# A change to a kernel

A Trainium2 kernel in raw Bass. Each change is traced through the code before it is run; then its result is given, and at the end why.

## The inputs

The reference program's inputs, by name, type and shape:

~~~text
x: float32 [64, 32, 256]
ctx_1024: float32 [64, 257, 256]
L0_xattn_Wk: float32 [256, 256]
L0_xattn_Wv: float32 [256, 256]
L0_xattn_bv: float32 [256]
L0_xattn_Wq: float32 [256, 256]
L0_xattn_bq: float32 [256]
L0_xattn_Wo: float32 [256, 256]
L0_xattn_bo: float32 [256]
L0_attn_w_qkv: float32 [256, 3072]
L0_attn_w_gate: float32 [256, 1024]
L0_attn_w_out: float32 [1024, 256]
L0_ffn_gate_w: float32 [8, 256]
L0_ffn_w1: float32 [8, 1024, 256]
L0_ffn_w2: float32 [8, 256, 1024]
L0_ffn_w3: float32 [8, 1024, 256]
~~~

## The kernel

This version passes the check below. Parts that the changes do not touch are left out, as marked.

~~~python
from contextlib import ExitStack
import numpy as np
import concourse.bass as bass
from concourse import mybir
F32 = mybir.dt.float32
F32R = mybir.dt.float32r
I32 = mybir.dt.int32
U32 = mybir.dt.uint32
ALU = mybir.AluOpType
ACT = mybir.ActivationFunctionType
AX = mybir.AxisListType
P = 128
B, T, D = 64, 32, 256
S = 257
DC = D // P
BT = P // T
NT = B // BT
KC = S // P
H, HD = 16, 64
HF = H * HD
FC = HF // P
E, HID = 8, 1024
HC = HID // P
TOP = 2
SLOT_TILES = (TOP * NT * P + E * (P - 1)) // P
SLOTS = SLOT_TILES * P
MAXT = NT
LN_EPS = 1e-5
DEN_EPS = 1e-6
C_ID = 0
C_MASK = C_ID + P
C_TWOS = C_MASK + T
C_LOW = C_TWOS + P
C_ONES = C_LOW + P
C_BATCH = C_ONES + P
C_IOTA = C_BATCH + BT
C_STEP = C_IOTA + E
C_TILE = C_STEP + MAXT
C_I128 = C_TILE + SLOT_TILES
# ... lines 40 to 46 stand in the diff
    c[:, C_ID:C_ID + P] = p[:, None] == p[None, :]
    c[:, C_MASK:C_MASK + T] = p[:, None] % T <= np.arange(T)[None, :]
    c[:, C_TWOS:C_TWOS + P] = 2.0 * (p[:, None] // T == p[None, :] // T)
    c[:, C_LOW:C_LOW + P] = p[:, None] < p[None, :]
    c[:, C_ONES:C_ONES + P] = 1.0
    c[:, C_BATCH:C_BATCH + BT] = p[:, None] // T == np.arange(BT)[None, :]
    c[:, C_IOTA:C_IOTA + E] = np.arange(E)
    c[:, C_STEP:C_STEP + MAXT] = P * np.arange(MAXT)
    c[:, C_TILE:C_TILE + SLOT_TILES] = np.arange(SLOT_TILES)
    c[:, C_I128:C_I128 + P] = p[None, :]
# ... lines 57 to 62 stand in the diff
        return
    eng.wait_ge(sem, value)
def skewed(eng, step, first, lo, hi, last):
    for t in range(first, lo):
        step(t, t % 2)
    with eng.Fori(0, (hi - lo) // 2) as i:
        for u in range(2):
            step(lo + 2 * i + u, (lo + u) % 2)
    for t in range(hi, last):
        step(t, t % 2)
def valid(t, n):
    return not isinstance(t, int) or 0 <= t < n
# ... lines 75 to 77 left out
def build(nc, ctx, a, out):
    BASE = 16512
    TOP_ADDR = 229344
    EXP_BYTES = 2 * DC * HID * 4
    W13_AT = TOP_ADDR - E * EXP_BYTES
    EARLY = 2
    LATE_AT = W13_AT + EARLY * EXP_BYTES
    slab = ctx.enter_context(nc.sbuf_tensor("slab", [P, (TOP_ADDR - BASE) // 4], F32))
    at = {"low": BASE, "late": LATE_AT}
    def place(name, shape, dtype=F32, where="low"):
        n = 4
        for d in shape[1:]:
            n *= d
        t = nc.alloc_sbuf_tensor_at(name, shape, dtype, offset=at[where])
        at[where] += (n + 31) // 32 * 32
        return t
    con = place("con", [P, C_END])
    bn6 = [place(f"bn6_{i}", [P, NT, 6]) for i in range(3)]
# ... lines 96 to 98 left out
    sq = place("sq", [P, NT])
    eps = place("eps", [P, 1])
    tile_e = place("tile_e", [P, SLOT_TILES], I32)
    slot_row = place("slot_row", [P, SLOT_TILES], I32)
    slot_w = place("slot_w", [P, SLOT_TILES])
    experts_at = at["low"]
    x_all = place("x_all", [P, NT, D])
    gw = place("gw", [P, DC, E])
# ... lines 107 to 110 left out
    ident = con[:, C_ID:C_ID + P]
    ones = con[:, C_ONES:C_ONES + P]
# ... lines 113 to 132 left out
    bias = place("bias", [P, D])
# ... lines 134 to 138 left out
    rs = place("rs", [P, 2, 1])
# ... lines 140 to 149 left out
    att = place("att", [P, 2, FC, 2, T], where="late")
    den = place("den", [P, 2, FC * 2 * T], where="late")
    neg = place("neg", [P, 2, 512], where="late")
    ex = place("ex", [P, 2, 512], where="late")
# ... lines 154 to 201 stand in the diff
    w_hi = place("w_hi", [P, 6, PC], F32R)
    w_lo = place("w_lo", [P, 6, PC], F32R)
# ... lines 204 to 212 left out
    ps = ctx.enter_context(nc.psum_tensor("ps", [P, 8, 512], F32))
    xn_d = nc.dram_tensor("xn_d", ((NT + 1) * P, D), F32, kind="Internal").ap()
    def sem(name):
        return ctx.enter_context(nc.semaphore(name))
    l_con, l_wx, l_wo, l_z = (sem(n) for n in ("l_con", "l_wx", "l_wo", "l_z"))
    XQ = 4
# ... lines 219 to 222 left out
    l_w13 = sem("l_w13")
    s_st, s_var, s_part, s_sqrt, s_rstd, s_bvb, s_mm, s_ev, s_zero, s_split_hi, s_split_lo = (
        sem(n) for n in ("s_st", "s_var", "s_part", "s_sqrt", "s_rstd", "s_bvb", "s_mm", "s_ev", "s_zero", "s_split_hi", "s_split_lo"))
    (x_ln, x_tr, x_xnT, x_qk, x_qkT, x_sc, x_max, x_nmax, x_exp, x_plast, x_pt, x_pT, x_pv, x_norm, x_ct, x_cT,
     x_out, x_bias, x_x1, x_bn) = (sem("x_" + n) for n in (
         "ln", "tr", "xnT", "qk", "qkT", "sc", "max", "nmax", "exp", "plast", "pt", "pT", "pv", "norm", "ct", "cT",
         "out", "bias", "x1", "bn"))
    (a_ln, a_tr, a_hi, a_lo, a_qk, a_neg, a_e, a_qku, a_gt, a_gtu, a_v, a_vu, a_sc, a_att, a_den, a_de, a_rec, a_norm,
     a_num, a_o, a_y, a_x2, a_bn) = (sem("a_" + n) for n in (
# ... lines 232 to 240 stand in the diff
     f_st) = (sem("f_" + n) for n in (
         "xs", "xtr", "xh", "xl", "up", "dn", "uhi", "ulo", "dhi", "dlo", "silu", "h", "t", "hh", "hl",
         "y", "st"))
    f_w2 = [sem("f_w2a"), sem("f_w2b")]
# ... lines 245 to 247 left out
    def _(sp):
        for buf, name in ((wq, "Wq"), (wk, "Wk"), (wv, "Wv"), (wo, "WoT")):
            sp.dma_start(buf[:, :, :], a[name].rearrange("(c p) n -> p c n", p=P)).then_inc(l_wx, 16)
# ... lines 251 to 268 left out
        sp.dma_start(w_out[:, :, :], a["w_out"].rearrange("(c p) n -> p c n", p=P)).then_inc(l_wo, 16)
        sp.dma_start(gw[:, :, :], a["gate"].rearrange("(c p) n -> p c n", p=P)).then_inc(l_wo, 16)
# ... lines 271 to 274 left out
                load(X_LO + 2 * i + u, u)
        for t in range(X_HI, NT):
# ... lines 277 to 300 stand in the diff
                wait(sp, f_dlo, 2 * (t - 1) + c + 1)
                sp.dma_start(w2_sb[:, c * HC // 2:(c + 1) * HC // 2, :].rearrange("p c d -> p (c d)"),
                             a["w2"][bass.ds(e, 1), :, c * HC // 2 * D:(c + 1) * HC // 2 * D].rearrange("e p n -> (e p) n")).then_inc(f_w2[c], 16)
        sp.wait_ge(r_done, 1)
# ... lines 305 to 307 left out
        sp.wait_ge(f_st, 16 * SLOT_TILES)
    @block.gpsimd
    def _(pool):
# ... lines 311 to 317 left out
        with pool.Fori(0, NT // 2) as i:
            for p in range(2):
# ... lines 320 to 322 left out
                pool.tensor_tensor(row, row, bias[:, :], ALU.add).then_inc(x_bias, 1)
                pool.wait_ge(l_stage[p], 16 * i + 16)
                pool.tensor_copy(hi_all[:, bass.ds(t * SW, SW)], stage[:, p, :]).then_inc(s_split_hi, 1)
# ... lines 326 to 340 stand in the diff
            pool.wait_ge(f_y, t + 1)
            wait(pool, f_st, 16 * t)
            pool.indirect_dma_start(out, bass.IndirectOffsetOnAxis(slot_row[:, t:t + 1], 0), y_sb[:, :], None,
                                    compute_op=ALU.add).then_inc(f_st, 16)
# ... lines 345 to 350 left out
    def _(pe):
# ... lines 352 to 357 left out
        for dc in range(DC):
# ... lines 359 to 362 left out
        for dc in range(DC):
# ... lines 364 to 367 left out
        for dc in range(DC):
# ... lines 369 to 377 left out
        def tr(t, p):
# ... lines 379 to 451 left out
        NR = NT // 2
# ... lines 453 to 462 left out
        def across(bank, f):
            for half in range(2):
                cols = slice(f + half * P, f + (half + 1) * P)
                for dc in range(DC):
                    m = mm3(ps[:, bank, half * 2 * P:(half + 1) * 2 * P], wa_hi[:, dc, cols], wa_lo[:, dc, cols],
                            xT_hi[:, dc, :], xT_lo[:, dc, :], dc == 0, dc == DC - 1)
# ... lines 469 to 481 stand in the diff
            for j in range(2):
                n = 2 * s + j
# ... lines 484 to 489 left out
        def a_scores(r, s):
            wait(pe, a_qku, 8 * r + 8)
            wait(pe, a_o, 8 * r)
            for c in range(FC):
                for b in range(BT):
                    tok = slice(s * P + b * T, s * P + (b + 1) * T)
                    for h in range(2):
                        rows = slice(h * HD, (h + 1) * HD)
# ... lines 498 to 507 left out
        def a_nums(r, s):
            wait(pe, a_norm, 2 * r + s + 1)
# ... lines 510 to 515 stand in the diff
                        rows = slice(b * T, (b + 1) * T)
                        m = pe.matmul(ps[h * HD:(h + 1) * HD, 4 + b, (s * FC + c) * T:(s * FC + c + 1) * T],
                                      v_sb[rows, s, (2 * c + h) * HD:(2 * c + h + 1) * HD], att[rows, s, c, h, :],
                                      start=True, stop=True, tile_position=(b * T, h * HD))
            m.then_inc(a_num, 1)
        def a_proj(r, u, s):
# ... lines 522 to 524 left out
            rows = slice(s * P, (s + 1) * P)
            for c in range(FC):
                m = mm3(ps[:, 6, s * D:(s + 1) * D], goh[:, c, rows], gol[:, u, c, rows], w_out_hi[:, c, :], w_out_lo[:, c, :],
# ... lines 528 to 533 stand in the diff
                wait(pe, a_lo, r + 1)
                a_qks(r, range(0, 2))
# ... lines 536 to 543 stand in the diff
                if now:
                    a_values(r, s)
            a_trs(r + 1)
# ... lines 547 to 585 stand in the diff
            wait(pe, f_xs, 16 * (t + 1))
            wait(pe, f_xl, t)
            for dc in range(DC):
# ... lines 589 to 602 left out
        def down(t):
# ... lines 604 to 607 left out
            for c in range(HC):
                half_ = c // (HC // 2)
# ... lines 610 to 637 left out
    def _(act):
# ... lines 639 to 646 left out
        def deviation(n):
            act.wait_ge(s_var, n + 1)
            act.activation(rstd[n][:, :], rstd[n][:, :], ACT.Sqrt, bias=eps[:, 0:1]).then_inc(s_sqrt, 1)
# ... lines 650 to 692 left out
        NR = NT // 2
# ... lines 694 to 699 left out
        def elu_parts(r, ns):
            for n in ns:
                wait(act, a_qk, 8 * r + n + 1)
                wait(act, a_e, 8 * r + n - 1)
                act.activation(neg[:, n % 2, :], ps[:, n % 4, :], ACT.Relu, scale=-1.0).then_inc(a_neg, 1)
                wait(act, a_neg, 8 * r + n + 1)
                wait(act, a_qku, 8 * r + n - 1)
                act.activation(ex[:, n % 2, :], neg[:, n % 2, :], ACT.Exp, scale=-1.0).then_inc(a_e, 1)
# ... lines 708 to 716 left out
        def gated_hi(r, u, s):
            wait(act, a_o, 8 * r + 4 * s + 4)
            wait(act, a_y, r)
            rows = slice(s * P, (s + 1) * P)
            for k in range(2):
                cs = slice(4 * k, 4 * k + 4)
                act.activation(goh[:, cs, rows], goT[:, u, cs, rows], ACT.Copy).then_inc(a_gh, 1)
        def den_ev(r):
# ... lines 725 to 738 stand in the diff
                    act.activation(goT[:, u, 2 * n:2 * n + 2, :].rearrange("p c n -> p (c n)"), ps[:, n, :], ACT.Tanh,
                                   scale=0.5).then_inc(a_gtu, 1)
            for s in range(2):
                if before:
                    gated_hi(r - 1, 1 - u, s)
                if now:
                    for j in range(2):
                        wait(act, a_v, 4 * r + 2 * s + j + 1)
                        wait(act, a_num, 2 * (r - 1) + s + 1)
                        act.activation(v_sb[:, s, j * 512:(j + 1) * 512], ps[:, 2 * s + j, :], ACT.Copy).then_inc(a_vu, 1)
# ... lines 749 to 765 stand in the diff
            for c in cs:
                wait(act, f_up, 4 * (t - 1) + c + 1)
                act.activation(w_hi[:, c, :].rearrange("p (c n) -> p c n", c=DC),
                               w13[:, bass.ds(e, 1), c % 2, :, c // 2 * 512:(c // 2 + 1) * 512].rearrange("p a c n -> p (a c) n"),
                               ACT.Copy).then_inc(f_uhi, 1)
# ... lines 771 to 801 left out
        def expert(t):
            return act.value_load(tile_e[0:1, bass.ds(t, 1)], min_val=0, max_val=E - 1) if valid(t, SLOT_TILES) else None
        def fstep(t):
# ... lines 805 to 810 left out
            up_hi(t + 1, (3,), e)
# ... lines 812 to 818 stand in the diff
        x_hi(0)
# ... lines 820 to 826 left out
    def _(dve):
        def row(t):
            return x_all[:, bass.ds(t, 1), :].rearrange("p a d -> p (a d)")
        def stats_of(t, n, done):
            dve.bn_stats(bn6[n][:, bass.ds(t, 1), :].rearrange("p a d -> p (a d)"), row(t)).then_inc(done, 1)
        def variance(n, done):
            even, odd = (lambda k: bn6[n][:, :, k]), (lambda k: bn6[n][:, :, 3 + k])
            dve.wait_ge(done, NT)
            dve.tensor_tensor(mean[n][:, :], even(1), odd(1), ALU.add).then_inc(s_part, 1)
            dve.tensor_tensor(half[:, :], even(1), odd(1), ALU.subtract).then_inc(s_part, 1)
            dve.tensor_tensor(rstd[n][:, :], even(2), odd(2), ALU.add).then_inc(s_part, 1)
            dve.wait_ge(s_part, 7 * n + 3)
            dve.tensor_scalar(mean[n][:, :], mean[n][:, :], 0.5, None, ALU.mult).then_inc(s_part, 1)
            dve.tensor_scalar(half[:, :], half[:, :], 0.5, None, ALU.mult).then_inc(s_part, 1)
            dve.wait_ge(s_part, 7 * n + 5)
            dve.tensor_tensor(sq[:, :], half[:, :], half[:, :], ALU.mult).then_inc(s_part, 1)
            dve.tensor_scalar(rstd[n][:, :], rstd[n][:, :], 1.0 / D, None, ALU.mult).then_inc(s_part, 1)
            dve.wait_ge(s_part, 7 * n + 7)
            dve.tensor_tensor(rstd[n][:, :], rstd[n][:, :], sq[:, :], ALU.add).then_inc(s_var, 1)
            dve.wait_ge(s_sqrt, n + 1)
            dve.reciprocal(rstd[n][:, :], rstd[n][:, :]).then_inc(s_rstd, 1)
            dve.wait_ge(s_rstd, n + 1)
        def normed(dst, t, n, done):
            dve.tensor_scalar(dst, row(t), mean[n][:, bass.ds(t, 1)], rstd[n][:, bass.ds(t, 1)],
                              ALU.subtract, ALU.mult).then_inc(done, 1)
# ... lines 852 to 861 left out
        def ln(t, p):
# ... lines 863 to 905 left out
        NR = NT // 2
# ... lines 907 to 924 left out
        def elu(r, n):
# ... lines 926 to 929 left out
            dst = kT if n % 2 else qT
            dve.scalar_tensor_tensor(dst[:, n // 2 * 2:n // 2 * 2 + 2, :].rearrange("p c n -> p (c n)"), ps[:, n % 4, :], 0.0,
                                     ex[:, n % 2, :], ALU.max, ALU.add).then_inc(a_qku, 1)
        def recip(r, k):
            if not valid(r, NR):
                return
# ... lines 936 to 946 stand in the diff
                g = goT[:, u, :, s * P + b * T:s * P + (b + 1) * T]
                num = ps[:, 4 + b, s * FC * T:(s + 1) * FC * T].rearrange("p (c t) -> p c t", t=T)
                dve.scalar_tensor_tensor(g, g, 1.0, num, ALU.add, ALU.mult).then_inc(a_o, 1)
        def pair(t, n):
            return t[:, 2 * n:2 * n + 2, :].rearrange("p c n -> p (c n)")
        def gated_lo(r, u, s):
            rows = slice(s * P, (s + 1) * P)
            for k in range(2):
                cs = slice(4 * k, 4 * k + 4)
                wait(dve, a_gh, 4 * r + 2 * s + k + 1)
                dve.tensor_tensor(gol[:, u, cs, rows], goT[:, u, cs, rows], goh[:, cs, rows].bitcast(F32),
                                  ALU.subtract).then_inc(a_gl, 1)
        def w_out_lows():
            for n in range(4):
                dve.wait_ge(a_wh, n + 1)
                dve.tensor_tensor(pair(w_out_lo, n), pair(w_out, n), pair(goh, n).bitcast(F32),
                                  ALU.subtract).then_inc(a_wl, 1)
        def x2(r):
# ... lines 965 to 970 stand in the diff
                masks(r - 1)
            elu(r, 0)
# ... lines 973 to 979 stand in the diff
            elu(r, 5)
            elu(r, 6)
# ... lines 982 to 1006 stand in the diff
                return
            for c in cs:
                wait(dve, f_uhi, 4 * t + c + 1)
                dve.tensor_tensor(w_lo[:, c, :].rearrange("p (c n) -> p c n", c=DC),
                                  w13[:, bass.ds(e, 1), c % 2, :, c // 2 * 512:(c // 2 + 1) * 512].rearrange("p a c n -> p (a c) n"),
# ... lines 1012 to 1069 stand in the diff
            cur = 1 - cur
        end = tiles[cur]
        link(dve.tensor_tensor(cmp2[:, :, :], con[:, C_TILE:C_TILE + SLOT_TILES].rearrange("p (t a) -> p t a", a=1).to_broadcast([P, SLOT_TILES, E]),
# ... lines 1073 to 1113 stand in the diff
            for c in range(2):
                wait(dve, f_dhi, 2 * t + c + 1)
                src = w2_sb[:, c * HC // 2:(c + 1) * HC // 2, :].rearrange("p c d -> p (c d)")
                dve.tensor_tensor(w_lo[:, 4 + c, :], src, w_hi[:, 4 + c, :].bitcast(F32), ALU.subtract).then_inc(f_dlo, 1)
# ... lines 1118 to 1136 left out
        def fstep(t):
# ... lines 1138 to 1141 left out
            up_lo(t + 1, (2,), e)
            x_lo(t + 1)
            up_lo(t + 1, (3,), e)
# ... lines 1145 to 1150 stand in the diff
            fstep(t)
        for t in range(SLOT_TILES - 1, SLOT_TILES + 1):
# ... lines 1153 to 1186 left out
~~~

## The check

Each version is built for the chip and then run in the instruction-level simulator with its race detector on. The run must end, and the outputs must be finite and agree with the reference within bounds. A version can fail by a data race, a semaphore race, a deadlock, NaN or inf, wrong values, a read of memory that it has not written, or a refusal by the build. The simulator fills memory that was never written with NaN and refuses most reads of bytes that still belong to an earlier tile.

## Change 1, to the kernel above

~~~diff
--- before.py
+++ after.py
@@ -40,7 +40,10 @@
 C_ID1 = C_I128 + P
 C_SPARE1 = C_ID1 + NT
 C_EPS2 = C_SPARE1 + 1
-C_END = C_EPS2 + 1
+C_OWNER = C_EPS2 + 1
+C_LOCAL = C_OWNER + E
+C_END = C_LOCAL + 1
+assert E * MAXT == P
 def constants():
     c = np.zeros((P, C_END), np.float32)
     p = np.arange(P)
@@ -57,6 +60,8 @@
     c[:, C_ID1:C_ID1 + NT] = p[:, None] + P * np.arange(NT)[None, :] + 1
     c[:, C_SPARE1] = p + NT * P + 1
     c[:, C_EPS2] = 2.0 * DEN_EPS
+    c[:, C_OWNER:C_OWNER + E] = p[:, None] // MAXT == np.arange(E)[None, :]
+    c[:, C_LOCAL] = p % MAXT
     return c
 def wait(eng, sem, value):
     if isinstance(value, int) and value <= 0:
@@ -154,48 +159,60 @@
     w_out_lo = place("w_out_lo", [P, FC, D], F32R, "late")
     goh = place("goh", [P, FC, 2 * P], F32R, "late")
     assert at["late"] <= TOP_ADDR - 2 * DC * 4 * HF * 4
+    final_at = at["low"]
     qT = place("qT", [P, FC, 2 * P])
     kT = place("kT", [P, FC, 2 * P])
     xT_hi = place("xT_hi", [P, DC, 2 * P], F32R)
     xT_lo = place("xT_lo", [P, DC, 2 * P], F32R)
     v_sb = place("v_sb", [P, 2, HF])
-    gol = nc.alloc_sbuf_tensor_at("gol", [P, 2, FC, 2 * P], F32R, offset=at["low"])
-    goT = place("goT", [P, 2, FC, 2 * P])
+    gol = nc.alloc_sbuf_tensor_at("gol", [P, 2, FC, 2 * P], F32R, offset=W13_AT)
+    goT = nc.alloc_sbuf_tensor_at("goT", [P, 2, FC, 2 * P], F32, offset=W13_AT)
     xn2 = place("xn2", [P, 2, D])
+    PC = 1024
+    xn3 = place("xn3", [P, 2, 2, D])
+    xT3 = place("xT3", [P, DC, 2 * P])
+    mean3 = place("mean3", [P, 2])
+    dif3 = place("dif3", [P, 2])
+    sum3 = place("sum3", [P, 2])
+    sq3 = place("sq3", [P, 2])
+    rstd3 = place("rstd3", [P, 2])
+    shift3 = place("shift3", [P, 2])
+    sc = place("sc", [P, 2, E])
+    m8 = place("m8", [P, 2, 8])
+    i8 = place("i8", [P, 2, 8], U32)
+    pick = place("pick", [P, 2, TOP])
+    chosen = place("chosen", [P, 2 * TOP, E])
+    both = place("both", [P, 2, E])
+    count = place("count", [P, NT + 1, E])
+    dv = place("dv", [P, 2])
+    e1 = place("e1", [P, 2])
+    e1p = place("e1p", [P, 2])
+    top_w = place("top_w", [P, 2, TOP])
+    w_h = place("w_h", [P, 2 * TOP], F32R)
+    w_l = place("w_l", [P, 2 * TOP], F32R)
+    prod = place("prod", [P, 2 * TOP, E])
+    rank = place("rank", [P, 2 * TOP])
+    pos = place("pos", [P, 2 * TOP], I32)
+    pos_tile = place("pos_tile", [P, 2 * TOP], I32)
+    pos_in = place("pos_in", [P, 2 * TOP], I32)
+    tilef = place("tilef", [P, 2 * TOP])
+    inf = place("inf", [P, 2 * TOP])
+    vtile = place("vtile", [P, 2 * TOP])
+    in_tile = place("in_tile", [P, 2 * TOP, P], F32R)
+    in_slot = place("in_slot", [P, 2 * TOP, P])
+    what = place("what", [P, 2 * TOP, 3, P], F32R)
+    table = place("table", [P, 3, P])
+    tiles = [place(f"tiles{i}", [P, 4 + E]) for i in range(2)]
     assert at["low"] <= W13_AT, (at, W13_AT)
-    PC = 1024
-    at["low"] = experts_at + 10 * PC * 4
-    at["late"] = LATE_AT
-    xn3 = place("xn3", [P, NT, D], where="late")
-    assert at["late"] <= LATE_AT + EXP_BYTES
-    xT3 = place("xT3", [P, 2, DC, P])
-    IN_SLOTS = 4
-    sc = place("sc", [P, NT, E])
-    m8 = place("m8", [P, NT, 8])
-    i8 = place("i8", [P, NT, 8], U32)
-    i8f = place("i8f", [P, NT, 8])
-    first = place("first", [P, NT, E])
-    second = place("second", [P, NT, E])
-    both = place("both", [P, NT, E])
-    scan = [place(f"scan{i}", [P, NT + 8, E]) for i in range(2)]
+    at["low"] = final_at
     cmp = place("cmp", [P, E, MAXT])
-    tiles = [place(f"tiles{i}", [P, 4 + E]) for i in range(2)]
-    slot = place("slot", [P, NT, E])
-    prod = place("prod", [P, NT, E])
-    posf = place("posf", [P, TOP * NT])
-    pos = place("pos", [P, TOP * NT], I32)
-    pos_tile = place("pos_tile", [P, TOP * NT], I32)
-    pos_in = place("pos_in", [P, TOP * NT], I32)
-    tilef = place("tilef", [P, TOP * NT])
-    inf = place("inf", [P, TOP * NT])
-    top_w = place("top_w", [P, TOP, NT])
+    own = place("own", [P, 2, E])
+    first = place("first", [P, 2])
+    goal = place("goal", [P, 1])
+    real = place("real", [P, 1])
+    sel = place("sel", [P, SLOT_TILES])
     cmp2 = place("cmp2", [P, SLOT_TILES, E])
     tef = place("tef", [P, SLOT_TILES])
-    dv = place("dv", [P, NT])
-    e1 = place("e1", [P, NT])
-    in_tile = place("in_tile", [P, TOP * NT, SLOT_TILES])
-    what = place("what", [P, TOP * NT, 2, SLOT_TILES])
-    in_slot = place("in_slot", [P, IN_SLOTS, 4, P])
     spare = place("spare", [P, SLOT_TILES])
     assert at["low"] <= W13_AT, (at, W13_AT)
     at["low"] = experts_at
@@ -232,9 +249,12 @@
          "ln", "tr", "hi", "lo", "qk", "neg", "e", "qk_used", "gate", "gate_used", "v", "v_used", "sc", "att", "den",
          "de", "rec", "norm", "num", "o", "y", "x2", "bn"))
     a_gh, a_gl, a_wh, a_wl, a_wr = (sem("a_" + n) for n in ("gate_hi", "gate_lo", "w_out_hi", "w_out_lo", "w_out_round"))
-    g_ln, g_tr, g_xT, g_mm, g_sc, g_max, g_idx, r_step, r_d, r_e1, r_sum, r_in, r_tab, r_map, r_done = (
-        sem(n) for n in ("g_ln", "g_tr", "g_xT", "g_mm", "g_sc", "g_max", "g_idx", "r_step", "r_d", "r_e1",
-                         "r_sum", "r_in", "r_tab", "r_map", "r_done"))
+    (g_part, g_var, g_sq, g_rs, g_ln, g_tr, g_xT, g_mm, g_sc, g_max, g_idx, g_pick, g_dv, g_e1, g_both, g_rank, g_rk, g_w,
+     g_pos, g_what, g_tab, g_acc) = (sem("g_" + n) for n in (
+         "part", "var", "sq", "rs", "ln", "tr", "xT", "mm", "sc", "max", "idx", "pick", "dv", "e1", "both", "rank", "rank_used",
+         "w", "pos", "what", "tab", "acc"))
+    g_wp, g_pp, g_zero = sem("g_w_part"), sem("g_pos_part"), sem("g_zero")
+    r_step, r_sum, r_sel, r_tab, r_map, r_done = (sem("r_" + n) for n in ("step", "sum", "sel", "tab", "map", "done"))
     g_keep = sem("g_keep")
     o_init = sem("o_init")
     (f_xs, f_xtr, f_xh, f_xl, f_up, f_dn, f_uhi, f_ulo, f_dhi, f_dlo, f_silu, f_h, f_t, f_hh, f_hl, f_y,
@@ -277,24 +297,14 @@
             load(t, t % 2)
         def load_expert(e):
             sp.dma_start(w13[:, e, :, :, :].rearrange("p w c h -> p (w c h)"), a["w13"][e, :, :]).then_inc(l_w13, 16)
-        for e in range(EARLY):
-            load_expert(e)
+        load_expert(1)
         sp.wait_ge(a_v, 4 * NT // 2)
         for e in range(E // 2, E):
             load_expert(e)
         sp.wait_ge(a_num, NT)
         sp.wait_ge(a_y, NT // 2)
-        for e in range(EARLY + 1, E // 2):
+        for e in (0, 2, 3):
             load_expert(e)
-        sp.wait_ge(a_x2, NT // 2)
-        sp.dma_start(out[0:NT * P, :].rearrange("(t p) d -> p t d", p=P), x_all[:, :, :]).then_inc(o_init, 16)
-        for q in range(XQ):
-            sp.wait_ge(g_ln, (q + 1) * NT // XQ)
-            ts = slice(q * NT // XQ, (q + 1) * NT // XQ)
-            sp.dma_start(xn_d[ts.start * P:ts.stop * P, :].rearrange("(t p) d -> p t d", p=P), xn3[:, ts, :]).then_inc(g_keep, 16)
-        sp.wait_ge(g_keep, 16 * XQ)
-        sp.wait_ge(g_tr, NT)
-        load_expert(EARLY)
         def load_w2(t):
             e = sp.value_load(tile_e[0:1, bass.ds(t, 1)], min_val=0, max_val=E - 1)
             for c in range(2):
@@ -326,15 +336,21 @@
                 pool.wait_ge(s_split_hi, t + 1)
                 pool.tensor_tensor(lo_all[:, bass.ds(t * SW, SW)], stage[:, p, :],
                                    hi_all[:, bass.ds(t * SW, SW)].bitcast(F32), ALU.subtract).then_inc(s_split_lo, 1)
+        for r in range(NT // 2):
+            rows = slice(2 * r * P, (2 * r + 2) * P)
+            pool.wait_ge(a_x2, r + 1)
+            pool.dma_start(out[rows, :].rearrange("(t p) d -> p t d", p=P), x_all[:, 2 * r:2 * r + 2, :]).then_inc(o_init, 16)
+            pool.wait_ge(g_ln, 2 * r + 2)
+            pool.dma_start(xn_d[rows, :].rearrange("(t p) d -> p t d", p=P), xn3[:, r % 2, :, :]).then_inc(g_keep, 16)
         def gather(t):
             if not valid(t, SLOT_TILES):
                 return
             wait(pool, f_xtr, t)
             pool.indirect_dma_start(xs_sb[:, :], None, xn_d, bass.IndirectOffsetOnAxis(slot_row[:, t:t + 1], 0)).then_inc(f_xs, 16)
         pool.wait_ge(l_z, 32)
-        pool.wait_ge(o_init, 16)
+        pool.wait_ge(o_init, 16 * NT // 2)
         pool.wait_ge(r_done, 1)
-        pool.wait_ge(g_keep, 16 * XQ)
+        pool.wait_ge(g_keep, 16 * NT // 2)
         def scatter(t):
             if not valid(t, SLOT_TILES):
                 return
@@ -469,13 +485,15 @@
             return m
         def a_qks(r, ns):
             for n in ns:
+                if n == 1:
+                    wait(pe, g_rk, 2 * (r - 2))
                 if n < 4:
                     wait(pe, a_vu, 4 * (r - 1) + n + 1)
                 else:
                     wait(pe, a_qku, 8 * r + n - 3)
                 across(n % 4, (n % 2) * HF + (n // 2) * 2 * P).then_inc(a_qk, 1)
-        def a_gates(r):
-            for n in range(4):
+        def a_gates(r, ns):
+            for n in ns:
                 wait(pe, a_qku, 8 * r + n + 5)
                 across(n, 3 * HF + n * 2 * P).then_inc(a_gt, 1)
         def a_values(r, s):
@@ -510,6 +528,9 @@
             wait(pe, a_x2, r)
             wait(pe, a_vu, 4 * r + 4)
             wait(pe, a_o, 8 * r + 4 * s)
+            wait(pe, g_xT, r)
+            wait(pe, g_sc, r)
+            wait(pe, g_acc, r - 1)
             for c in range(FC):
                 for h in range(2):
                     for b in range(BT):
@@ -528,6 +549,42 @@
                         c == 0, c == FC - 1)
             if s == 1:
                 m.then_inc(a_y, 1)
+        def g_trs(r, u):
+            if not valid(r, NR):
+                return
+            wait(pe, g_ln, 2 * r + 2)
+            for dc in range(DC):
+                for s in range(2):
+                    m = pe.transpose(ps[:, 6, dc * 2 * P + s * P:dc * 2 * P + (s + 1) * P],
+                                     xn3[:, u, s, dc * P:(dc + 1) * P], ident)
+            m.then_inc(g_tr, 1)
+        def g_logits(r):
+            if not valid(r, NR):
+                return
+            wait(pe, g_xT, r + 1)
+            wait(pe, a_de, min(2 * r + 4, NT))
+            for s in range(2):
+                for dc in range(DC):
+                    m = pe.matmul(ps[:, 5, s * E:(s + 1) * E], xT3[:, dc, s * P:(s + 1) * P], gw[:, dc, :],
+                                  start=dc == 0, stop=dc == DC - 1)
+            m.then_inc(g_mm, 1)
+        def g_ranks(r):
+            if not valid(r, NR):
+                return
+            wait(pe, g_both, r + 1)
+            wait(pe, a_vu, min(4 * r + 12, 2 * NT))
+            pe.matmul(ps[:, 1, 0:2 * E], con[:, C_LOW:C_LOW + P], both[:, :, :].rearrange("p t e -> p (t e)"), start=True, stop=False)
+            pe.matmul(ps[:, 1, 0:2 * E], ones, count[:, 2 * r:2 * r + 2, :].rearrange("p t e -> p (t e)"),
+                      start=False, stop=True).then_inc(g_rank, 1)
+        def g_table(r):
+            if not valid(r, NR):
+                return
+            wait(pe, g_what, r + 1)
+            wait(pe, a_de, min(2 * r + 6, NT))
+            for n in range(2 * TOP):
+                m = pe.matmul(ps[:, 4, 0:3 * P], in_tile[:, n, :], what[:, n, :, :].rearrange("p k s -> p (k s)"),
+                              start=n == 0, stop=n == 2 * TOP - 1)
+            m.then_inc(g_tab, 1)
         def astep(r, u):
             now, before = valid(r, NR), valid(r - 1, NR)
             if now:
@@ -536,8 +593,15 @@
             if before:
                 a_dens(r - 1)
             if now:
-                a_qks(r, range(2, 8))
-                a_gates(r)
+                a_qks(r, range(2, 6))
+            g_trs(r - 2, u)
+            if now:
+                a_qks(r, range(6, 8))
+                a_gates(r, range(0, 2))
+            g_logits(r - 2)
+            g_table(r - 3)
+            if now:
+                a_gates(r, range(2, 4))
             for s in range(2):
                 if before:
                     a_nums(r - 1, s)
@@ -547,39 +611,22 @@
             for s in range(2):
                 if before:
                     a_proj(r - 1, 1 - u, s)
+                if s == 0:
+                    g_ranks(r - 2)
                 if now:
                     a_scores(r, s)
         a_trs(0)
         pe.wait_ge(s_split_lo, NPIECE)
         pe.wait_ge(l_wo, 32)
-        for r in range(NR + 1):
+        for r in range(NR + 3):
             astep(r, r % 2)
-        def gstep(t, p):
-            if valid(t, NT):
-                wait(pe, g_ln, t + 1)
-                wait(pe, g_xT, t - 1)
-                for dc in range(DC):
-                    m = pe.transpose(ps[:, p, dc * P:(dc + 1) * P],
-                                     xn3[:, t, dc * P:(dc + 1) * P], ident)
-                m.then_inc(g_tr, 1)
-            if valid(t - 1, NT):
-                wait(pe, g_xT, t)
-                wait(pe, g_sc, t - 2)
-                for dc in range(DC):
-                    m = pe.matmul(ps[:, 2 + 1 - p, 0:E], xT3[:, 1 - p, dc, :], gw[:, dc, :], start=dc == 0, stop=dc == DC - 1)
-                m.then_inc(g_mm, 1)
-        for t in range(NT + 1):
-            gstep(t, t % 2)
-        pe.wait_ge(r_sum, 1)
-        pe.matmul(ps[:, 4, 0:NT * E], con[:, C_LOW:C_LOW + P], both[:, :, :].rearrange("p t e -> p (t e)"), start=True, stop=True)
-        pe.matmul(ps[:, 5, 0:NT * E], ones, both[:, :, :].rearrange("p t e -> p (t e)"), start=True, stop=True).then_inc(r_sum, 1)
-        for q in range(TOP * NT // 4):
-            pe.wait_ge(r_in, q + 1)
-            for k in range(4):
-                n = 4 * q + k
-                m = pe.matmul(ps[:, 6, 0:2 * SLOT_TILES], in_slot[:, q % IN_SLOTS, k, :], what[:, n, :, :].rearrange("p a t -> p (a t)"),
-                              start=n == 0, stop=n == TOP * NT - 1)
-            m.then_inc(r_tab, 1)
+        wait(pe, g_both, NR)
+        pe.matmul(ps[:, 3, 0:E], ones, count[:, NT, :], start=True, stop=True).then_inc(r_sum, 1)
+        pe.wait_ge(g_acc, NR)
+        pe.wait_ge(r_sel, 1)
+        pe.matmul(ps[:, 2, 0:SLOT_TILES], table[:, 0, :], sel[:, :], start=True, stop=True)
+        pe.matmul(ps[:, 2, SLOT_TILES:2 * SLOT_TILES], table[:, 1, :], sel[:, :], start=True, stop=False)
+        pe.matmul(ps[:, 2, SLOT_TILES:2 * SLOT_TILES], table[:, 2, :], sel[:, :], start=False, stop=True).then_inc(r_tab, 1)
         def xtr(t):
             if not valid(t, SLOT_TILES):
                 return
@@ -725,14 +772,56 @@
             for s in range(2):
                 wait(act, a_den, 2 * r + s + 1)
                 act.activation(den[:, s, :], ps[:, 4 + s, :], ACT.Identity, bias=con[:, C_EPS2:C_EPS2 + 1]).then_inc(a_de, 1)
+        def g_sqrt(r):
+            if not valid(r, NR):
+                return
+            wait(act, g_var, r + 1)
+            act.activation(rstd3[:, :], rstd3[:, :], ACT.Sqrt, bias=eps[:, 0:1]).then_inc(g_sq, 1)
+        def g_lns(r, u):
+            if not valid(r, NR):
+                return
+            wait(act, g_rs, 2 * r + 2)
+            wait(act, g_keep, 16 * (r - 1))
+            for s in range(2):
+                act.activation(xn3[:, u, s, :], x_all[:, 2 * r + s, :], ACT.Identity, scale=rstd3[:, s:s + 1],
+                               bias=shift3[:, s:s + 1]).then_inc(g_ln, 1)
+        def g_xT_ev(r):
+            if not valid(r, NR):
+                return
+            wait(act, g_tr, r + 1)
+            wait(act, g_mm, r)
+            act.activation(xT3[:, :, :], ps[:, 6, :].rearrange("p (c d) -> p c d", c=DC), ACT.Copy).then_inc(g_xT, 1)
+        def g_exp(r):
+            if not valid(r, NR):
+                return
+            wait(act, g_dv, r + 1)
+            wait(act, g_w, r)
+            act.activation(e1[:, :], dv[:, :], ACT.Exp).then_inc(g_e1, 1)
+        def g_whats(r):
+            if not valid(r, NR):
+                return
+            wait(act, g_pos, 8 * r + 8)
+            wait(act, g_w, r + 1)
+            wait(act, g_tab, r)
+            for n in range(2 * TOP):
+                t = 2 * r + n // TOP
+                for k, factor in enumerate((con[:, C_ID1 + t:C_ID1 + t + 1], w_h[:, n:n + 1].bitcast(F32), w_l[:, n:n + 1].bitcast(F32))):
+                    m = act.activation(what[:, n, k, :], in_slot[:, n, :], ACT.Identity, scale=factor)
+            m.then_inc(g_what, 1)
         def astep(r, u):
             now, before = valid(r, NR), valid(r - 1, NR)
             if now:
                 elu_parts(r, range(0, 2))
             if before:
                 den_ev(r - 1)
+            g_sqrt(r - 2)
             if now:
-                elu_parts(r, range(2, 8))
+                elu_parts(r, range(2, 4))
+            g_lns(r - 2, u)
+            if now:
+                elu_parts(r, range(4, 8))
+            g_xT_ev(r - 2)
+            if now:
                 for n in range(4):
                     wait(act, a_gt, 4 * r + n + 1)
                     wait(act, a_y, r - 1)
@@ -749,17 +838,11 @@
             a_hi_ev(r + 1)
             if r == 0:
                 w_out_round()
+            g_exp(r - 2)
+            g_whats(r - 2)
         a_hi_ev(0)
-        for r in range(NR + 1):
+        for r in range(NR + 3):
             astep(r, r % 2)
-        deviation(2)
-        def gstep(t, p):
-            wait(act, g_tr, t + 1)
-            wait(act, g_mm, t - 1)
-            act.activation(xT3[:, p, :, :], ps[:, p, 0:D].rearrange("p (c d) -> p c d", c=DC), ACT.Copy).then_inc(g_xT, 1)
-        skewed(act, gstep, 0, 4, NT, NT)
-        act.wait_ge(r_d, 1)
-        act.activation(e1[:, :], dv[:, :], ACT.Exp).then_inc(r_e1, 1)
         def up_hi(t, cs, e):
             if not valid(t, SLOT_TILES):
                 return
@@ -812,7 +895,7 @@
             down_hi(t)
             y_ev(t - 1)
             h_hi(t)
-        act.wait_ge(o_init, 16)
+        act.wait_ge(o_init, 16 * NT // 2)
         act.wait_ge(r_map, 1)
         act.wait_ge(l_w13, 16 * E)
         up_hi(0, range(4), expert(0))
@@ -936,11 +1019,10 @@
             s, half_ = k // 2, slice(k % 2 * 256, (k % 2 + 1) * 256)
             wait(dve, a_de, 2 * r + s + 1)
             dve.reciprocal(den[:, s, half_], den[:, s, half_]).then_inc(a_rec, 1)
-        def norm_att(r):
-            for s in range(2):
-                wait(dve, a_rec, 4 * r + 2 * s + 2)
-                a = att[:, s, :, :, :].rearrange("p c h t -> p (c h t)")
-                dve.tensor_tensor(a, a, den[:, s, :], ALU.mult).then_inc(a_norm, 1)
+        def norm_att(r, s):
+            wait(dve, a_rec, 4 * r + 2 * s + 2)
+            a = att[:, s, :, :, :].rearrange("p c h t -> p (c h t)")
+            dve.tensor_tensor(a, a, den[:, s, :], ALU.mult).then_inc(a_norm, 1)
         def gated(r, u, s):
             wait(dve, a_num, 2 * r + s + 1)
             for b in range(BT):
@@ -965,6 +1047,110 @@
             rows = x_all[:, bass.ds(2 * r, 2), :].rearrange("p a d -> p (a d)")
             wait(dve, a_y, r + 1)
             dve.tensor_tensor(rows, ps[:, 6, :], rows, ALU.add).then_inc(a_x2, 1)
+        def g_stats(r):
+            rows = bn6[2][:, 2 * r:2 * r + 2, :]
+            wait(dve, a_x2, r + 1)
+            for s in range(2):
+                stats_of(2 * r + s, 2, a_bn)
+            wait(dve, a_bn, 2 * r + 2)
+            dve.tensor_tensor(mean3[:, :], rows[:, :, 1], rows[:, :, 4], ALU.add).then_inc(g_part, 1)
+            dve.tensor_tensor(dif3[:, :], rows[:, :, 1], rows[:, :, 4], ALU.subtract).then_inc(g_part, 1)
+            dve.tensor_tensor(sum3[:, :], rows[:, :, 2], rows[:, :, 5], ALU.add).then_inc(g_part, 1)
+            wait(dve, g_part, 4 * r + 3)
+            dve.scalar_tensor_tensor(sq3[:, :], dif3[:, :], 0.25, dif3[:, :], ALU.mult, ALU.mult).then_inc(g_part, 1)
+            wait(dve, g_part, 4 * r + 4)
+            dve.scalar_tensor_tensor(rstd3[:, :], sum3[:, :], 1.0 / D, sq3[:, :], ALU.mult, ALU.add).then_inc(g_var, 1)
+        def g_rstd(r):
+            if not valid(r, NR):
+                return
+            wait(dve, g_sq, r + 1)
+            dve.reciprocal(rstd3[:, :], rstd3[:, :]).then_inc(g_rs, 1)
+            wait(dve, g_rs, 2 * r + 1)
+            dve.scalar_tensor_tensor(shift3[:, :], mean3[:, :], -0.5, rstd3[:, :], ALU.mult, ALU.mult).then_inc(g_rs, 1)
+        def g_accept(r):
+            if not valid(r, NR):
+                return
+            wait(dve, g_tab, r + 1)
+            dst = table[:, :, :].rearrange("p k s -> p (k s)")
+            if r == 0:
+                dve.tensor_copy(dst, ps[:, 4, 0:3 * P]).then_inc(g_acc, 1)
+            else:
+                wait(dve, g_acc, r)
+                dve.tensor_tensor(dst, dst, ps[:, 4, 0:3 * P], ALU.add).then_inc(g_acc, 1)
+        def g_scores(r):
+            if not valid(r, NR):
+                return
+            wait(dve, g_mm, r + 1)
+            dve.tensor_copy(sc[:, :, :].rearrange("p s e -> p (s e)"), ps[:, 5, 0:2 * E]).then_inc(g_sc, 1)
+        def g_top(r):
+            if not valid(r, NR):
+                return
+            wait(dve, g_sc, r + 1)
+            for s in range(2):
+                dve.max(m8[:, s, :], sc[:, s, :]).then_inc(g_max, 1)
+            wait(dve, g_max, 2 * r + 2)
+            for s in range(2):
+                dve.max_index(i8[:, s, :], m8[:, s, :], sc[:, s, :]).then_inc(g_idx, 1)
+            wait(dve, g_e1, r)
+            dve.tensor_tensor(dv[:, :], m8[:, :, 1], m8[:, :, 0], ALU.subtract).then_inc(g_dv, 1)
+            wait(dve, g_idx, 2 * r + 2)
+            dve.tensor_copy(pick[:, :, :], i8[:, :, 0:TOP]).then_inc(g_pick, 1)
+            wait(dve, g_pick, 3 * r + 1)
+            dve.tensor_tensor(chosen[:, :, :], pick[:, :, :].rearrange("p s (k a) -> p (s k) a", a=1).to_broadcast([P, 2 * TOP, E]),
+                              con[:, C_IOTA:C_IOTA + E].rearrange("p (a e) -> p a e", a=1).to_broadcast([P, 2 * TOP, E]),
+                              ALU.is_equal).then_inc(g_pick, 1)
+            wait(dve, g_pick, 3 * r + 2)
+            wait(dve, g_rank, r)
+            by_k = chosen[:, :, :].rearrange("p (s k) e -> p s k e", k=TOP)
+            dve.tensor_tensor(both[:, :, :], by_k[:, :, 0, :], by_k[:, :, 1, :], ALU.add).then_inc(g_pick, 1)
+            wait(dve, g_pick, 3 * r + 3)
+            wait(dve, g_both, r)
+            dve.tensor_tensor(count[:, 2 * r + 1, :], count[:, 2 * r, :], both[:, 0, :], ALU.add).then_inc(r_step, 1)
+            wait(dve, r_step, r + 1)
+            dve.tensor_tensor(count[:, 2 * r + 2, :], count[:, 2 * r + 1, :], both[:, 1, :], ALU.add).then_inc(g_both, 1)
+        def g_weights(r):
+            if not valid(r, NR):
+                return
+            wait(dve, g_e1, r + 1)
+            dve.tensor_scalar(e1p[:, :], e1[:, :], 1.0, None, ALU.add).then_inc(g_wp, 1)
+            wait(dve, g_wp, 4 * r + 1)
+            dve.reciprocal(top_w[:, :, 0], e1p[:, :]).then_inc(g_wp, 1)
+            wait(dve, g_wp, 4 * r + 2)
+            dve.tensor_tensor(top_w[:, :, 1], e1[:, :], top_w[:, :, 0], ALU.mult).then_inc(g_wp, 1)
+            wait(dve, g_wp, 4 * r + 3)
+            wait(dve, g_what, r)
+            flat = top_w[:, :, :].rearrange("p s k -> p (s k)")
+            dve.tensor_copy(w_h[:, :], flat).then_inc(g_wp, 1)
+            wait(dve, g_wp, 4 * r + 4)
+            dve.tensor_tensor(w_l[:, :], flat, w_h[:, :].bitcast(F32), ALU.subtract).then_inc(g_w, 1)
+        def g_places(r):
+            if not valid(r, NR):
+                return
+            wait(dve, g_rank, r + 1)
+            seen = ps[:, 1, 0:2 * E].rearrange("p (s e) -> p s e", e=E)
+            by_k = lambda b: b[:, :, :].rearrange("p (s k) e -> p s k e", k=TOP)
+            for k in range(TOP):
+                dve.tensor_tensor(by_k(prod)[:, :, k, :], by_k(chosen)[:, :, k, :], seen, ALU.mult).then_inc(g_rk, 1)
+            wait(dve, g_rk, 2 * r + 2)
+            dve.reduce_sum(rank[:, :], prod[:, :, :], AX.X).then_inc(g_pp, 1)
+            wait(dve, g_pp, 7 * r + 1)
+            dve.tensor_copy(pos[:, :], rank[:, :]).then_inc(g_pp, 1)
+            wait(dve, g_pp, 7 * r + 2)
+            dve.tensor_scalar(pos_in[:, :], pos[:, :], P - 1, None, ALU.bitwise_and).then_inc(g_pp, 1)
+            dve.tensor_scalar(pos_tile[:, :], pos[:, :], P.bit_length() - 1, None, ALU.logical_shift_right).then_inc(g_pp, 1)
+            wait(dve, g_pp, 7 * r + 4)
+            dve.tensor_copy(inf[:, :], pos_in[:, :]).then_inc(g_pp, 1)
+            dve.tensor_copy(tilef[:, :], pos_tile[:, :]).then_inc(g_pp, 1)
+            wait(dve, g_pp, 7 * r + 6)
+            dve.scalar_tensor_tensor(vtile[:, :], pick[:, :, :].rearrange("p s k -> p (s k)"), float(MAXT), tilef[:, :],
+                                     ALU.mult, ALU.add).then_inc(g_pp, 1)
+            wait(dve, g_what, r)
+            for n in range(2 * TOP):
+                dve.tensor_scalar(in_slot[:, n, :], con[:, C_I128:C_I128 + P], inf[:, n:n + 1], None, ALU.is_equal).then_inc(g_pos, 1)
+            wait(dve, g_pp, 7 * r + 7)
+            wait(dve, g_tab, r)
+            for n in range(2 * TOP):
+                dve.tensor_scalar(in_tile[:, n, :], con[:, C_I128:C_I128 + P], vtile[:, n:n + 1], None, ALU.is_equal).then_inc(g_pos, 1)
         def astep(r, u):
             before = valid(r - 1, NR)
             if before:
@@ -973,7 +1159,10 @@
             elu(r, 1)
             recip(r - 1, 0)
             elu(r, 2)
+            g_rstd(r - 2)
             recip(r - 1, 1)
+            if before:
+                norm_att(r - 1, 0)
             elu(r, 3)
             elu(r, 4)
             recip(r - 1, 2)
@@ -982,25 +1171,34 @@
             recip(r - 1, 3)
             elu(r, 7)
             if before:
-                norm_att(r - 1)
+                norm_att(r - 1, 1)
+            g_accept(r - 3)
+            g_scores(r - 2)
             a_lns(r + 1)
             if before:
-                for s in range(2):
-                    gated(r - 1, 1 - u, s)
-                    gated_lo(r - 1, 1 - u, s)
+                gated(r - 1, 1 - u, 0)
+                gated_lo(r - 1, 1 - u, 0)
+            g_top(r - 2)
+            if before:
+                gated(r - 1, 1 - u, 1)
+                gated_lo(r - 1, 1 - u, 1)
             a_lo_ev(r + 1)
             if r == 0:
                 w_out_lows()
+            g_weights(r - 2)
+            g_places(r - 2)
             if before:
                 x2(r - 1)
-                wait(dve, a_x2, r)
-                for s in range(2):
-                    stats_of(2 * (r - 1) + s, 2, a_bn)
+                g_stats(r - 1)
+        for b in tiles:
+            dve.memset(b[:, 0:4], 0.0).then_inc(g_zero, 1)
+        dve.memset(count[:, 0, :], 0.0).then_inc(g_zero, 1)
+        dve.wait_ge(g_zero, 3)
         dve.wait_ge(s_split_lo, NPIECE)
         dve.wait_ge(l_z, 32)
         a_lns(0)
         a_lo_ev(0)
-        for r in range(NR + 1):
+        for r in range(NR + 3):
             astep(r, r % 2)
         def up_lo(t, cs, e):
             if not valid(t, SLOT_TILES):
@@ -1012,58 +1210,18 @@
                                   w_hi[:, c, :].bitcast(F32).rearrange("p (c n) -> p c n", c=DC), ALU.subtract).then_inc(f_ulo, 1)
         def expert(t):
             return dve.value_load(tile_e[0:1, bass.ds(t, 1)], min_val=0, max_val=E - 1) if valid(t, SLOT_TILES) else None
-        variance(2, a_bn)
-        def g_lns(t, p):
-            if not valid(t, NT):
-                return
-            normed(xn3[:, bass.ds(t, 1), :].rearrange("p a d -> p (a d)"), t, 2, g_ln)
-        def pick(t, p):
-            if not valid(t, NT):
-                return
-            wait(dve, g_mm, t + 1)
-            dve.tensor_copy(sc[:, bass.ds(t, 1), :].rearrange("p a n -> p (a n)"), ps[:, 2 + p, 0:E]).then_inc(g_sc, 1)
-        def gstep(t, p):
-            g_lns(t + 2, p)
-            pick(t, p)
-        skewed(dve, gstep, -2, 4, NT - 2, NT)
-        dve.wait_ge(g_sc, NT)
-        for t in range(NT):
-            dve.max(m8[:, t, :], sc[:, t, :]).then_inc(g_max, 1)
-        dve.wait_ge(g_max, NT)
-        for t in range(NT):
-            dve.max_index(i8[:, t, :], m8[:, t, :], sc[:, t, :]).then_inc(g_idx, 1)
-        dve.wait_ge(g_idx, NT)
-        steps = [0]
+        steps = [NR]
         def link(m):
             steps[0] += 1
             m.then_inc(r_step, 1)
             dve.wait_ge(r_step, steps[0])
-        dve.tensor_tensor(dv[:, :], m8[:, :, 1], m8[:, :, 0], ALU.subtract).then_inc(r_d, 1)
-        link(dve.tensor_copy(i8f[:, :, :], i8[:, :, :]))
-        iota = con[:, C_IOTA:C_IOTA + E].rearrange("p (a e) -> p a e", a=1).to_broadcast([P, NT, E])
-        for k, dst in enumerate((first, second)):
-            link(dve.tensor_tensor(dst[:, :, :], i8f[:, :, k:k + 1].to_broadcast([P, NT, E]), iota, ALU.is_equal))
-        dve.tensor_tensor(both[:, :, :], first[:, :, :], second[:, :, :], ALU.add).then_inc(r_sum, 1)
-        for b in scan:
-            link(dve.memset(b[:, 0:8, :], 0.0))
-        for b in tiles:
-            link(dve.memset(b[:, 0:4], 0.0))
-        dve.wait_ge(r_e1, 1)
-        link(dve.tensor_scalar(dv[:, :], e1[:, :], 1.0, None, ALU.add))
-        link(dve.reciprocal(top_w[:, 0, :], dv[:, :]))
-        link(dve.tensor_tensor(top_w[:, 1, :], e1[:, :], top_w[:, 0, :], ALU.mult))
-        dve.wait_ge(r_sum, 2)
-        link(dve.tensor_copy(scan[0][:, 8:, :], ps[:, 5, 0:NT * E].rearrange("p (t e) -> p t e", e=E)))
-        cur = 0
-        for d in (1, 2, 4, 8):
-            link(dve.tensor_tensor(scan[1 - cur][:, 8:, :], scan[cur][:, 8:, :], scan[cur][:, 8 - d:8 - d + NT, :], ALU.add))
-            cur = 1 - cur
-        seen = scan[cur]
-        total = seen[:, 8 + NT - 1, :]
-        link(dve.tensor_tensor(cmp[:, :, :], total.rearrange("p (e a) -> p e a", a=1).to_broadcast([P, E, MAXT]),
+        dve.wait_ge(r_sum, 1)
+        link(dve.tensor_tensor(cmp[:, :, :], ps[:, 3, 0:E].rearrange("p (e a) -> p e a", a=1).to_broadcast([P, E, MAXT]),
                                con[:, C_STEP:C_STEP + MAXT].rearrange("p (a m) -> p a m", a=1).to_broadcast([P, E, MAXT]),
                                ALU.is_gt))
         link(dve.reduce_sum(tiles[0][:, 4:], cmp[:, :, :], AX.X))
+        dve.tensor_copy(own[:, 1, :], tiles[0][:, 4:]).then_inc(r_step, 1)
+        steps[0] += 1
         cur = 0
         for d in (1, 2, 4):
             link(dve.tensor_tensor(tiles[1 - cur][:, 4:], tiles[cur][:, 4:], tiles[cur][:, 4 - d:4 - d + E], ALU.add))
@@ -1073,41 +1231,23 @@
                                end[:, 4:].rearrange("p (a e) -> p a e", a=1).to_broadcast([P, SLOT_TILES, E]), ALU.is_ge))
         link(dve.reduce_sum(tef[:, :], cmp2[:, :, :], AX.X))
         dve.tensor_scalar(tile_e[:, :], tef[:, :], float(E - 1), None, ALU.min).then_inc(r_map, 1)
-        dve.wait_ge(r_map, 1)
-        link(dve.tensor_tensor(slot[:, :, :], ps[:, 4, 0:NT * E].rearrange("p (t e) -> p t e", e=E), seen[:, 7:7 + NT, :], ALU.add))
-        link(dve.scalar_tensor_tensor(slot[:, :, :], end[:, 3:3 + E].rearrange("p (a e) -> p a e", a=1).to_broadcast([P, NT, E]),
-                                      float(P), slot[:, :, :], ALU.mult, ALU.add))
-        for k, chosen in enumerate((first, second)):
-            link(dve.tensor_tensor(prod[:, :, :], chosen[:, :, :], slot[:, :, :], ALU.mult))
-            link(dve.reduce_sum(posf[:, k * NT:(k + 1) * NT], prod[:, :, :], AX.X))
-        link(dve.tensor_copy(pos[:, :], posf[:, :]))
-        dve.tensor_scalar(pos_tile[:, :], pos[:, :], P.bit_length() - 1, None, ALU.logical_shift_right).then_inc(r_step, 1)
-        dve.tensor_scalar(pos_in[:, :], pos[:, :], P - 1, None, ALU.bitwise_and).then_inc(r_step, 1)
+        owner = con[:, C_OWNER:C_OWNER + E]
+        dve.tensor_tensor(own[:, 0, :], end[:, 3:3 + E], owner, ALU.mult).then_inc(r_step, 1)
+        dve.tensor_tensor(own[:, 1, :], own[:, 1, :], owner, ALU.mult).then_inc(r_step, 1)
         steps[0] += 2
         dve.wait_ge(r_step, steps[0])
-        dve.tensor_copy(tilef[:, :], pos_tile[:, :]).then_inc(r_step, 1)
-        dve.tensor_copy(inf[:, :], pos_in[:, :]).then_inc(r_step, 1)
+        link(dve.reduce_sum(first[:, :], own[:, :, :], AX.X))
+        dve.tensor_tensor(goal[:, :], first[:, 0:1], con[:, C_LOCAL:C_LOCAL + 1], ALU.add).then_inc(r_step, 1)
+        dve.tensor_tensor(real[:, :], first[:, 1:2], con[:, C_LOCAL:C_LOCAL + 1], ALU.is_gt).then_inc(r_step, 1)
         steps[0] += 2
         dve.wait_ge(r_step, steps[0])
-        link(dve.tensor_tensor(in_tile[:, :, :], con[:, C_TILE:C_TILE + SLOT_TILES].rearrange("p (a t) -> p a t", a=1).to_broadcast([P, TOP * NT, SLOT_TILES]),
-                               tilef[:, :].rearrange("p (n a) -> p n a", a=1).to_broadcast([P, TOP * NT, SLOT_TILES]), ALU.is_equal))
-        for k in range(TOP):
-            half_ = slice(k * NT, (k + 1) * NT)
-            dve.tensor_tensor(what[:, half_, 0, :], in_tile[:, half_, :],
-                              con[:, C_ID1:C_ID1 + NT].rearrange("p (t a) -> p t a", a=1).to_broadcast([P, NT, SLOT_TILES]),
-                              ALU.mult)
-            dve.tensor_tensor(what[:, half_, 1, :], in_tile[:, half_, :],
-                              top_w[:, k, :].rearrange("p (t a) -> p t a", a=1).to_broadcast([P, NT, SLOT_TILES]), ALU.mult)
-        for q in range(TOP * NT // 4):
-            wait(dve, r_tab, q - IN_SLOTS + 1)
-            dve.tensor_tensor(in_slot[:, q % IN_SLOTS, :, :], con[:, C_I128:C_I128 + P].rearrange("p (a s) -> p a s", a=1).to_broadcast([P, 4, P]),
-                              inf[:, 4 * q:4 * q + 4].rearrange("p (n a) -> p n a", a=1).to_broadcast([P, 4, P]),
-                              ALU.is_equal).then_inc(r_in, 1)
-        up_lo(0, range(4), expert(0))
-        dve.wait_ge(r_tab, TOP * NT // 4)
-        link(dve.tensor_scalar(spare[:, :], ps[:, 6, 0:SLOT_TILES], 0.0, con[:, C_SPARE1:C_SPARE1 + 1], ALU.is_equal, ALU.mult))
-        link(dve.tensor_copy(slot_w[:, :], ps[:, 6, SLOT_TILES:2 * SLOT_TILES]))
-        dve.scalar_tensor_tensor(slot_row[:, :], ps[:, 6, 0:SLOT_TILES], -1.0, spare[:, :], ALU.add, ALU.add).then_inc(r_done, 1)
+        dve.tensor_scalar(sel[:, :], con[:, C_TILE:C_TILE + SLOT_TILES], goal[:, :], real[:, :], ALU.is_equal, ALU.mult).then_inc(r_sel, 1)
+        dve.wait_ge(r_tab, 1)
+        link(dve.tensor_scalar(spare[:, :], ps[:, 2, 0:SLOT_TILES], 0.0, con[:, C_SPARE1:C_SPARE1 + 1], ALU.is_equal, ALU.mult))
+        link(dve.tensor_copy(slot_w[:, :], ps[:, 2, SLOT_TILES:2 * SLOT_TILES]))
+        dve.scalar_tensor_tensor(slot_row[:, :], ps[:, 2, 0:SLOT_TILES], -1.0, spare[:, :], ALU.add, ALU.add).then_inc(r_done, 1)
+        dve.wait_ge(r_map, 1)
+        up_lo(0, range(2), expert(0))
         def down_lo(t):
             if not valid(t, SLOT_TILES):
                 return
@@ -1145,6 +1285,7 @@
             down_lo(t)
             h_lo(t)
         x_lo(0)
+        up_lo(0, range(2, 4), expert(0))
         for t in range(2):
             fstep(t)
         with dve.Fori(2, SLOT_TILES - 1) as t:
~~~

### Trace

1. The diff in order.
 - Constants: adds C_OWNER and C_LOCAL, and asserts E*MAXT == P.
 - SBUF: goT and gol move to W13_AT; xn3 shrinks to [P,2,2,D]. The router buffers now sit beside the attention ones, and the final routing buffers start at final_at.
 - Semaphores: most of the g_* set is new.
 - SP: reorders the expert loads and drops the o_init and g_keep stores. Pool: eight per-pair stores each, on o_init and g_keep.
 - PE: g_trs (bank 6), g_logits (5), g_ranks (1), g_table (4), with new waits in a_qks and a_nums; final matmuls in banks 3 and 2.
 - ACT: g_sqrt, g_lns, g_xT_ev, g_exp, g_whats; the wait on o_init becomes 128.
 - DVE: g_stats through g_places, norm_att split per s, a new final routing, and up_lo(0) split in two.

2. Constants. NT = 16, so MAXT = 16, E = 8 and E*MAXT = 128 = P. SLOT_TILES = 5112 // 128 = 39. Each owner column names 16 partitions, and vtile = 16*expert + tile is at most 127. The assert holds.

3. goT and gol. Each is 2*8*256*4 = 16384 bytes at W13_AT, which is exactly EXP_BYTES, expert 0's place. They shared one offset before too: gated_lo subtracts in place. Does load_expert(0) arrive too soon? SP first waits for a_num NT (16) and a_y NT//2 (8). a_y = 8 means that the last a_proj has read gol, and the ACT and DVE accesses to goT lead into it. Expert 1's bytes start right after goT. Ordered.

4. Low space. From final_at the printed placements come to about 50 KiB, but lines 107-149, partly left out, fix final_at, so no total can be formed. Expert buffers after w_lo are left out too.

5. PSUM, at step R of astep.
 - Bank 6: g_trs(R-2) waits for g_ln 2R-2, which comes after x2(R-2) and its statistics. a_nums(R-1) waits for g_xT R-1 before a_proj writes bank 6 again.
 - Bank 5: g_logits waits for a_de 2R, and a_nums for g_sc R-1.
 - Bank 4: g_table(R-3) waits for a_de 2R, and a_nums for g_acc R-2, which is g_accept(R-3).
 - Bank 1: g_ranks(R-2) waits for a_vu 4R+4, all the values of step R. The next n == 1 projection waits for g_rk 2(R-1), both products of g_places(R-2).

 In the tail, g_table(6) at R = 9 waits for g_what 7, which stands behind g_places(6) on DVE and so behind gated(7). The banks are kept apart.

6. Deadlock? At a middle step, R = 4:
 - ACT g_sqrt(2) needs g_var 3, from g_stats(2) in DVE step 3.
 - DVE g_rstd(2) comes after elu(4,2), whose ACT part follows g_sqrt.
 - ACT g_lns(2) then precedes elu_parts 4-7. PE has issued a_qks 2-5 before g_trs(2), and a_qks 6-7 before g_logits(2).
 - g_top(2) raises g_both before PE reaches g_ranks(2). g_places(2) needs that g_rank and raises g_pos 24 for ACT g_whats(2).

 At R = 10 only g_table(7) and g_accept(7) remain; the min() caps at a_de 16 and a_vu 32 are reachable. No cycle shows.

7. Router arithmetic. count[:,0,:] is zeroed before use. count[2r] and count[2r+1] hold per-partition sums, so the ones matmul adds earlier tiles and C_LOW adds earlier rows. ID1 is at most 2048 and the weights are split into w_h and w_l. r_step receives 8 increments in g_top, and steps starts at NR = 8. These agree.

8. x_all reuse. w_hi chunks 0-3 are 16384 bytes, the size of x_all, and both start at experts_at. ACT waits for o_init 16*NT//2 = 128, the full count of eight stores, so no partial count can pass. The g_stats reads precede g_rs, which ACT has already waited on.

9. xn3 reuse on g_keep. xn3 has two halves: g_lns(r, u) writes half r % 2, and Pool stores it with `pool.dma_start(xn_d[rows, :]..., xn3[:, r % 2, :, :]).then_inc(g_keep, 16)`. Before overwriting, ACT runs `wait(act, g_keep, 16 * (r - 1))`.
 - r = 0 and 1: the values are -16 and 0, so no wait.
 - r = 2: wait for 16, meant as store 0 done, since half 0 is rewritten.
 - r = 7: wait for 96, meant as stores 0 to 5 done.

10. Can another increment meet that wait? Store 1 is issued after `pool.wait_ge(a_x2, 2)` and `pool.wait_ge(g_ln, 4)`. g_lns(1) raises g_ln to 4 one astep before g_lns(2) waits. Pool waits for g_keep nowhere in this loop, and ACT's waits for r = 0 and 1 are skipped. So stores 0 and 1 may both be in flight, with an out store between them. By r = 7 the in-flight pair is stores 5 and 6, the same shape.

11. Does one Pool queue close this? The Trainium skill on DMA says that a DMA's sixteen increments come from engines that finish independently, and that two in-flight DMAs sharing one semaphore let the later one's early completions fill the earlier one's count. It asks for one semaphore per in-flight slot. Nothing orders DMAs across the engines, so issue order does not close it: 10 increments from store 0 and 6 from store 1 make 16 while xn3 half 0 is still being read.

12. g_rs, g_tr and g_mm come from compute engines that never wait on g_keep, and g_xT from ACT, which has not waited on it before r = 2. The only other reader is Pool's final `g_keep, 16 * NT // 2`, after the loop. The link is missing.

13. Contrast with the kernel's other DMA counts. gather waits for f_xtr t, and scatter for f_st 16*t, before reissuing; l_stage[p] and f_w2[c] have a semaphore per slot; l_w13 and o_init are awaited only at their full totals. g_keep alone is now awaited at an intermediate count with two stores open.

14. Weighing. Banks, deadlock, arithmetic and the expert 0 overlay close. What is left is the g_keep wait at r = 2, which increments of store 0 or of store 1 can satisfy. A data race on xn3 would be its consequence, but the ambiguous wait is met first. The forecast is a semaphore race. The doubt is whether the detector treats stores from one Pool queue as completing in order, and what the left-out placements hold.

Verdict before the run: it fails with a semaphore race (chance of passing: 27 in 100).

### Result

The version failed with a semaphore race.

~~~text
SemaphoreRace: Activation (I-6606) waits for semaphore $205 g_keep >= 16, which can be met by Pool (I-437) (incremented it to 16) and also by Pool (I-441) (incremented it to 32): on hardware the wait may pass after either.
~~~

## Why change 1 failed

Another version passed the same check. Against the failing version:

~~~diff
--- before.py
+++ after.py
@@ -254,8 +254,8 @@
          "part", "var", "sq", "rs", "ln", "tr", "xT", "mm", "sc", "max", "idx", "pick", "dv", "e1", "both", "rank", "rank_used",
          "w", "pos", "what", "tab", "acc"))
     g_wp, g_pp, g_zero = sem("g_w_part"), sem("g_pos_part"), sem("g_zero")
+    g_keep = [sem("g_keep0"), sem("g_keep1")]
     r_step, r_sum, r_sel, r_tab, r_map, r_done = (sem("r_" + n) for n in ("step", "sum", "sel", "tab", "map", "done"))
-    g_keep = sem("g_keep")
     o_init = sem("o_init")
     (f_xs, f_xtr, f_xh, f_xl, f_up, f_dn, f_uhi, f_ulo, f_dhi, f_dlo, f_silu, f_h, f_t, f_hh, f_hl, f_y,
      f_st) = (sem("f_" + n) for n in (
@@ -341,7 +341,7 @@
             pool.wait_ge(a_x2, r + 1)
             pool.dma_start(out[rows, :].rearrange("(t p) d -> p t d", p=P), x_all[:, 2 * r:2 * r + 2, :]).then_inc(o_init, 16)
             pool.wait_ge(g_ln, 2 * r + 2)
-            pool.dma_start(xn_d[rows, :].rearrange("(t p) d -> p t d", p=P), xn3[:, r % 2, :, :]).then_inc(g_keep, 16)
+            pool.dma_start(xn_d[rows, :].rearrange("(t p) d -> p t d", p=P), xn3[:, r % 2, :, :]).then_inc(g_keep[r % 2], 16)
         def gather(t):
             if not valid(t, SLOT_TILES):
                 return
@@ -350,7 +350,8 @@
         pool.wait_ge(l_z, 32)
         pool.wait_ge(o_init, 16 * NT // 2)
         pool.wait_ge(r_done, 1)
-        pool.wait_ge(g_keep, 16 * NT // 2)
+        for p in range(2):
+            pool.wait_ge(g_keep[p], 16 * NT // 4)
         def scatter(t):
             if not valid(t, SLOT_TILES):
                 return
@@ -781,7 +782,7 @@
             if not valid(r, NR):
                 return
             wait(act, g_rs, 2 * r + 2)
-            wait(act, g_keep, 16 * (r - 1))
+            wait(act, g_keep[u], 16 * (r // 2))
             for s in range(2):
                 act.activation(xn3[:, u, s, :], x_all[:, 2 * r + s, :], ACT.Identity, scale=rstd3[:, s:s + 1],
                                bias=shift3[:, s:s + 1]).then_inc(g_ln, 1)
@@ -1246,7 +1247,7 @@
         link(dve.tensor_scalar(spare[:, :], ps[:, 2, 0:SLOT_TILES], 0.0, con[:, C_SPARE1:C_SPARE1 + 1], ALU.is_equal, ALU.mult))
         link(dve.tensor_copy(slot_w[:, :], ps[:, 2, SLOT_TILES:2 * SLOT_TILES]))
         dve.scalar_tensor_tensor(slot_row[:, :], ps[:, 2, 0:SLOT_TILES], -1.0, spare[:, :], ALU.add, ALU.add).then_inc(r_done, 1)
-        dve.wait_ge(r_map, 1)
+        dve.wait_ge(r_done, 1)
         up_lo(0, range(2), expert(0))
         def down_lo(t):
             if not valid(t, SLOT_TILES):
~~~

The message names the ACT wait `g_keep >= 16`; by the arithmetic it is g_lns(2), where `wait(act, g_keep, 16 * (r - 1))` gives 16. I-437 and I-441, which bring the count to 16 and 32, are the stores of pairs 0 and 1, the first two to raise it. Store 1 needs `a_x2` 2 and `g_ln` 4, both reached without store 0 having completed, and Pool waits for g_keep nowhere in that loop. So 16 need not mean store 0, whose half of xn3 is rewritten next.

The rule is in the message and in the Trainium skill's DMA page: sixteen engines finish independently, and two in-flight DMAs on one semaphore can fill each other's count. The passing kernel kept all sixteen tiles in xn3 and awaited g_keep only at the total `16 * XQ`.

The repair cures it. `then_inc(g_keep[r % 2], 16)` and `wait(act, g_keep[u], 16 * (r // 2))` count each half alone: at r = 2, g_keep[0] must reach 16, and store 2 cannot help, since it needs `g_ln` 6, raised only after that wait. The final waits ask 64 of each. The passing version differs in one more line: before `up_lo(0, range(2), expert(0))` DVE waits for `r_done` in place of `r_map`. That line does not touch g_keep and cannot remove the reported fault; whether the old wait was a fault of its own is not shown by either run.

A chip could be harmed: ACT may overwrite xn3 while store 0 still reads it, leaving wrong rows in xn_d (not run).

The trace in hindsight. Steps 9 to 11 decided it: the values -16, 0, 16 and 96 recount, and `g_ln` 4 does come from g_lns(1), one astep earlier. Recounted as well: 39 slot tiles, 16384 bytes for goT and for x_all, `g_pos` 24 for r = 2, eight r_step increments, and 50464 bytes of printed placements against "about 50 KiB". Step 13's "g_keep alone" rests partly on left-out lines, since waits on several load semaphores are not printed; step 4 says openly that its total cannot be formed. The result settles the doubt about one Pool queue: the checker does not take its stores as completing in order. The trace named no second fault, and it did not examine the `r_map` wait before up_lo(0), which the passing version also changes.

To carry over. When a change shrinks a DMA source to two alternating halves, check whether the reuse wait is an intermediate count on a semaphore shared by both halves' stores, and whether the next store can be issued before the awaited one has completed.
